# A change to a kernel

A Trainium2 kernel in raw Bass. Each change is traced through the code before it is run; then its result is given, and at the end why.

## The inputs

From the reference program:

~~~python
kernel_name = 'mk_gnn_ffn_d1_gnn_r16_0cce89'
~~~

The reference program's inputs, by name, type and shape:

~~~text
x: float32 [3125, 256]
src: int32 [103125]
dst: int32 [103125]
edge_weight1: float32 [103125, 1]
L0_gnn_mW1: float32 [513, 256]
L0_gnn_mb1: float32 [256]
L0_gnn_ln_g: float32 [256]
L0_gnn_ln_b: float32 [256]
L0_gnn_mW2: float32 [256, 256]
L0_gnn_mb2: float32 [256]
L0_gnn_uW1: float32 [512, 256]
L0_gnn_ub1: float32 [256]
L0_gnn_uW2: float32 [256, 256]
L0_gnn_ub2: float32 [256]
L0_ffn_attention_mask: float32 [8, 1, 1, 256]
L0_ffn_wr: float32 [256, 1]
L0_ffn_br: float32 [1]
L0_ffn_w1: float32 [256, 1024]
L0_ffn_b1: float32 [1024]
L0_ffn_w2: float32 [1024, 256]
L0_ffn_b2: float32 [256]
~~~

## The kernel

This version passes the check below. Parts that the changes do not touch are left out, as marked.

~~~python
from contextlib import ExitStack
import concourse.bass as bass
from concourse import mybir
F32 = mybir.dt.float32
BF16 = mybir.dt.bfloat16
I32 = mybir.dt.int32
I16 = mybir.dt.int16
F32R = mybir.dt.float32r
ALU = mybir.AluOpType
ACT = mybir.ActivationFunctionType
AX_X = mybir.AxisListType.X
P = 128
NODES, D = 3125, 256
EDGES = 103125
NB = 125
BLOCKS = NODES // NB
COLS = 13
SUPERS = 62
EC = SUPERS * COLS
FULL = P - 1
EVEN = FULL // 16 * 16
TAIL = EDGES - FULL * EC
# ... lines 23 to 44 stand in the diff
    mW2, mb2 = io["L0_gnn_mW2"], io["L0_gnn_mb2"]
    uW1, ub1, uW2, ub2 = io["L0_gnn_uW1"], io["L0_gnn_ub1"], io["L0_gnn_uW2"], io["L0_gnn_ub2"]
    wr, br, w1, b1 = io["L0_ffn_wr"], io["L0_ffn_br"], io["L0_ffn_w1"], io["L0_ffn_b1"]
    w2, b2, out = io["L0_ffn_w2"], io["L0_ffn_b2"], io["out"]
    b_table = nc.dram_tensor("b_table", (NODES, D), F32, kind="Internal").ap()
# ... lines 50 to 56 stand in the diff
    with ExitStack() as whole:
        def alloc(stack, name, shape, dt):
            return stack.enter_context(nc.sbuf_tensor(name, shape, dt))
        def semaphore(stack, name):
            return stack.enter_context(nc.semaphore(name))
        h_sb = alloc(whole, "h_sb", [NB, BLOCKS, D], F32)
        identf = alloc(whole, "identf", [P, P], F32)
        exph = alloc(whole, "exph", [P, BLOCKS], F32)
# ... lines 65 to 69 left out
        wts = (alloc(whole, "uw1", [P, 4, D], F32), alloc(whole, "uw2", [P, 2, D], F32),
               alloc(whole, "ub1c", [P, 2], F32), alloc(whole, "ub2b", [P, D], F32), alloc(whole, "wrb", [P, D], F32),
               alloc(whole, "brb", [P, 1], F32))
        edge_mem = ExitStack()
        a_sb = alloc(edge_mem, "a_sb", [P, BLOCKS, 2, D], F32R)
        w2g = alloc(edge_mem, "w2g", [P, 2, D], F32)
        identb = alloc(edge_mem, "identb", [P, P], BF16)
        iota_n = alloc(edge_mem, "iota_n", [P, P], BF16)
        rec = alloc(edge_mem, "rec", [P, TILES, 8], BF16)
        rec_flat = rec[:, :, :].rearrange("p t w -> p (t w)")
# ... lines 80 to 86 stand in the diff
            def sem(name):
                return semaphore(ctx, name)
            a_mem = a_sb[:, :, :, :].rearrange("p b n d -> p (b n d)")
            src_i = a_mem[:, 0:EC].bitcast(I32)
            dst_i = a_mem[:, EC:2 * EC].bitcast(I32)
# ... lines 92 to 113 left out
            upto, jump = lists[:, 2 * BLOCKS:3 * BLOCKS, :], lists[:, 3 * BLOCKS:, :]
            recT = agg_all[:, 0:TG * P * 4].bitcast(BF16).rearrange("p (g r w) -> p g r w", g=TG, w=8)
            we8 = sb("we8", [P, SUPERS, BLOCKS + 1], BF16)
            sm = sb("sm", [P, 2, 2, BLOCKS + 1], F32)
            fresh_b = sb("fresh_b", [P, 2, BLOCKS + 1], F32)
            rows_b = sb("rows_b", [P, 4, BLOCKS], F32)
            dsum = sb("dsum", [P, SUPERS], F32)
# ... lines 121 to 130 stand in the diff
            tri = sb("tri", [P, P], BF16)
            onesb = sb("onesb", [P, P], BF16)
# ... lines 133 to 149 left out
            psX = ctx.enter_context(nc.psum_tensor("psX", [P, 512], F32))
            psV = ctx.enter_context(nc.psum_tensor("psV", [P, 512], F32))
            psK = ctx.enter_context(nc.psum_tensor("psK", [P, 6, 512], F32))
# ... lines 153 to 209 left out
            s_recT = [sem(f"s_recT{g}") for g in range(TG)]
            s_rx = sem("s_rx")
            s_locc = sem("s_locc")
            s_ewc = sem("s_ewc")
# ... lines 214 to 219 stand in the diff
            @block.sync
            def _(sp):
# ... lines 222 to 224 left out
                sp.dma_start(src_i[FULL:P, 0:TAIL], src[FULL * EC:EDGES].rearrange("(p t) -> p t", p=1)).then_inc(s_src, 16)
                sp.dma_start(w_last[WP:P, :], mW1[2 * D:2 * D + 1, :].broadcast_to([P - WP, D])).then_inc(s_last, 16)
# ... lines 227 to 236 left out
                sp.dma_start(rec_d[0:TILES * P, :].rearrange("(p t) w -> p (t w)", p=P),
                             rec[:, 0:TILES, :].rearrange("p t w -> p (t w)")).then_inc(s_zeroed, 16)
# ... lines 239 to 241 left out
                sp.wait_ge(s_scat, 16 * SUPERS)
# ... lines 243 to 253 left out
                sp.wait_ge(s_rows_out, 32 * TG)
# ... lines 255 to 259 left out
            def _(act):
# ... lines 261 to 266 left out
                act.dma_start(ew_f[FULL:P, 0:TAIL], ew[FULL * EC:EDGES, :].rearrange("(p t) a -> p (t a)", p=1)).then_inc(s_edges, 16)
                act.dma_start(dst_i[FULL:P, 0:TAIL], dst[FULL * EC:EDGES].rearrange("(p t) -> p t", p=1)).then_inc(s_edges, 16)
                def cast(i):
                    if i == 1:
                        act.wait_ge(s_edges, 96)
                        nc.scalar.activation(vals[:, :, 1], ew_f[:, :], ACT.Copy).then_inc(s_cast, 1)
                        nc.scalar.activation(g3[:, :], dst_i[:, :], ACT.Copy).then_inc(s_cast, 1)
# ... lines 274 to 276 left out
                    elif i == 6:
                        act.wait_ge(s_planes, 1)
                        nc.scalar.activation(vals[:, :, 2], g1[:, :], ACT.Copy).then_inc(s_cast, 1)
                    elif i == 10:
                        act.wait_ge(s_planes, 3)
                        nc.scalar.activation(vals[:, :, 4], g4[:, :], ACT.Copy).then_inc(s_cast, 1)
                    elif i == 14:
                        act.wait_ge(s_planes, 4)
                        nc.scalar.activation(vals[:, :, 3], g2[:, :], ACT.Copy).then_inc(s_cast, 1)
                for i in range(SUPERS // 2):
                    act.wait_ge(s_totp, i + 1)
                    nc.scalar.activation(tot[:, :, 2 * i:2 * i + 2].rearrange("p b s -> p s b"),
                                         psX[:, 0:2 * BLOCKS].rearrange("p (s b) -> p s b", s=2), ACT.Copy).then_inc(s_tot, 1)
# ... lines 290 to 296 left out
                def weight_rows(b):
                    nc.scalar.activation(a_sb[WP:P, b, :, :], w_parts[WP:P, :, :], ACT.Copy).then_inc(s_wrows, 1)
                def ab_rows(b):
                    act.wait_ge(s_ab, b + 1)
                    act.wait_ge(s_wrows, b + 1)
                    nc.scalar.activation(a_sb[0:NB, b, 0, :], psA[0:NB, 0:D], ACT.Copy).then_inc(s_hi, 1)
                    if b >= 2:
                        act.wait_ge(s_bst[b % 2], 16 * (b // 2))
                    nc.scalar.activation(b_out[:, b % 2, :], psB[0:NB, 0:D], ACT.Copy).then_inc(s_bo, 1)
                def turned(b):
# ... lines 307 to 309 left out
                    nc.scalar.activation(hT[:, b % 2, :, 0:NB], psX[:, 0:2 * P].rearrange(
                        "p (k n) -> p k n", k=2)[:, :, 0:NB], ACT.Copy).then_inc(s_hT, 1)
                def window(s):
# ... lines 313 to 315 left out
                    nc.scalar.activation(recw[:, s % 4, :, 0:PLANES], psK[:, s % 3, 0:PLANES * WIN].rearrange(
                        "p (n w) -> p w n", n=PLANES), ACT.Copy).then_inc(s_recw, 1)
# ... lines 318 to 323 left out
                for s in range(SUPERS):
# ... lines 325 to 333 left out
                    if s == 2 * BLOCKS + 2:
                        act.wait_ge(s_row, 1)
# ... lines 336 to 345 stand in the diff
                    nc.scalar.activation(ew_c[0:n, g, :, :], recT[0:n, g, :, 1:4].rearrange("t r n -> t n r"),
                                         ACT.Copy).then_inc(s_ewc, 1)
                act.wait_ge(s_tbl, 16)
                act.wait_ge(s_rows_in, 16)
            @block.gpsimd
            def _(pool):
# ... lines 352 to 361 left out
                pool.affine_select(out=tri[:, :], in_=onesb[:, :], compare_op=ALU.is_gt, fill=0.0, base=0,
                                   pattern=[[1, P]], channel_multiplier=-1).then_inc(s_pool, 1)
# ... lines 364 to 369 left out
                pool.memset(identf[:, :], 0.0).then_inc(s_pool, 1)
                pool.memset(exph[:, :], -0.5).then_inc(s_pool, 1)
                pool.wait_ge(s_pool, 10)
                pool.affine_select(out=identf[:, :], in_=identf[:, :], compare_op=ALU.not_equal, fill=1.0, base=0,
                                   pattern=[[-1, P]], channel_multiplier=1).then_inc(s_pool, 1)
                pool.wait_ge(s_pool, 11)
                pool.tensor_copy(identb[:, :], identf[:, :]).then_inc(s_pool, 1)
                pool.memset(to_all[:, :], 1.0).then_inc(s_pool, 1)
                pool.wait_ge(s_pool, 13)
                pool.affine_select(out=to_all[:, :], in_=to_all[:, :], compare_op=ALU.is_gt, fill=0.0, base=-(P - 2),
                                   pattern=[[0, P]], channel_multiplier=1).then_inc(s_to_all, 1)
                pool.iota(node_col[:, :], pattern=[[0, 1]], base=1, channel_multiplier=1,
                          allow_small_or_imprecise_dtypes=True).then_inc(s_to_all, 1)
                pool.memset(recw[:, :, :, :], 0.0).then_inc(s_pool, 1)
                pool.iota(k8[:, :], pattern=[[0, 1]], base=0, channel_multiplier=1,
# ... lines 385 to 394 stand in the diff
                    if i == 3:
                        pool.wait_ge(s_cast, 1)
                        pool.tensor_tensor(g1[:, :], ew_f[:, :], vals[:, :, 1], ALU.subtract).then_inc(s_planes, 1)
                    elif i == 5:
                        pool.wait_ge(s_cast, 3)
                        pool.tensor_scalar(g4[:, :], g4[:, :], MAGIC, None, ALU.add).then_inc(s_planes, 1)
                    elif i == 7:
                        pool.wait_ge(s_planes, 2)
                        pool.tensor_scalar(g4[:, :], g4[:, :], -MAGIC, None, ALU.add).then_inc(s_planes, 1)
# ... lines 404 to 406 left out
                    elif i == 15:
                        pool.wait_ge(s_cast, 5)
                        pool.tensor_scalar(g4[:, :], g4[:, :], -64.0, None, ALU.mult).then_inc(s_planes, 1)
# ... lines 410 to 445 left out
                pool.affine_select(out=vals[:, TAIL:EC, 0], in_=vals[:, TAIL:EC, 0], compare_op=ALU.is_gt, fill=0.0,
                                   base=FULL, pattern=[[0, EC - TAIL]], channel_multiplier=-1).then_inc(s_planes, 1)
                pool.wait_ge(s_upto, 1)
                pool.tensor_tensor(upto[:, :, :], upto[:, :, :], tot[:, :, :], ALU.subtract).then_inc(s_jump, 1)
                pool.wait_ge(s_jump, 1)
                pool.wait_ge(s_base, 1)
                pool.tensor_tensor(upto[:, :, :], upto[:, :, :], fresh[:, :, :], ALU.subtract).then_inc(s_jump, 1)
                pool.wait_ge(s_jump, 2)
                pool.tensor_tensor(upto[:, :, :], upto[:, :, :],
                                   rows_b[:, 3, :].unsqueeze(2).broadcast_to([P, BLOCKS, SUPERS]), ALU.add).then_inc(s_jump, 1)
# ... lines 456 to 458 left out
                pool.tensor_copy(jump[:, 0, :], upto[:, 0, :]).then_inc(s_jump, 1)
                pool.tensor_scalar(jump[:, BLOCKS, :], upto[:, BLOCKS - 1, :], -1.0, None, ALU.mult).then_inc(s_jump, 1)
# ... lines 461 to 471 left out
            def _(pe):
# ... lines 473 to 475 left out
                def totals(i):
# ... lines 477 to 479 left out
                    for t in range(0, COLS, 4):
                        mm = pe.matmul(psX[:, 0:2 * BLOCKS].rearrange("p (h b) -> p h b", h=2), onesb[:, :],
                                       four[:, i % 2, :, t, :], start=(t == 0), stop=(t == COLS - 1))
                    mm.then_inc(s_totp, 1)
                def count(i):
                    if i >= 3:
                        pe.wait_ge(s_sel, i - 2)
                    for h in range(2):
                        to = bank(2 * i + h)
                        pe.matmul(to[:, :, :], tri[:, :], eq[:, i % EQR, h, 1:COLS + 1, :], start=True, stop=False)
                        for d in range(1, COLS, 4):
                            mm = pe.matmul(to[:, d:COLS, :], onesb[:, :], four[:, i % 2, h, 0:COLS - d, :],
                                           start=False, stop=False)
                    mm.then_inc(s_cnt, 1)
                def bases(i):
                    pe.wait_ge(s_we, i + 1)
                    for h in range(2):
                        s = 2 * i + h
                        mm = pe.matmul(bank(s)[:, :, :], onesb[:, :],
# ... lines 499 to 512 left out
                for k in range(2):
                    mm = pe.matmul(psC[0:1, 0:D], bcol[:, k:k + 1], w2raw[:, k, :], start=(k == 0), stop=(k == 1))
                mm.then_inc(s_c, 1)
                def turn(b):
# ... lines 517 to 519 left out
                    for k in range(2):
                        mm = pe.transpose(psX[:, k * P:k * P + NB], h_sb[:, b, k * P:(k + 1) * P],
                                          identf[0:NB, 0:NB])
                    mm.then_inc(s_hx, 1)
                def tables(b):
# ... lines 525 to 528 left out
                    for n, to in enumerate((psA, psB)):
                        for k in range(2):
                            mm = pe.matmul(to[0:NB, 0:D], hT[:, b % 2, k, 0:NB], wij[:, k, n * D:(n + 1) * D],
# ... lines 532 to 535 left out
                def route(s):
# ... lines 537 to 539 left out
                    for t in range(COLS):
                        mm = pe.matmul(psK[:, s % 3, 0:PLANES * WIN], or_[:, s % 2, t, :],
# ... lines 542 to 558 left out
                for g in range(TG):
# ... lines 560 to 563 left out
                    for k, plane in enumerate((0, 4, 5)):
                        mm = pe.transpose(psR[:, g % 2, k, 0:n], recT[0:n, g, :, plane], identb[0:n, 0:n])
                    mm.then_inc(s_rx, 1)
            @block.vector
            def _(dve):
                links = [0]
                def link(ins):
                    links[0] += 1
                    ins.then_inc(s_dve, 1)
                    dve.wait_ge(s_dve, links[0])
# ... lines 574 to 591 left out
                def starts(i):
# ... lines 593 to 597 left out
                    V.tensor_tensor_scan(we8[:, 2 * i:2 * i + 2, :].rearrange("p s b -> p (s b)"),
                                         fresh_v,
                                         sm[:, 1, :, :].rearrange("p s b -> p (s b)"), 0.0, ALU.mult, ALU.add).then_inc(s_we, 1)
                    dve.wait_ge(s_we, i + 1)
                def select(i):
                    dve.wait_ge(s_rank, i + 1)
                    k, c = 2 * (i % 3), 2 * COLS
                    V.tensor_tensor(prod[:, :, :].rearrange("p (h t) b -> p h (t b)", h=2),
                                    psK[:, k:k + 2, 0:COLS * BLOCKS],
                                    eq[:, i % EQR, :, 1:COLS + 1, :].rearrange("p h t b -> p h (t b)"),
                                    ALU.mult).then_inc(s_sel, 1)
# ... lines 609 to 632 left out
                V.scalar_tensor_tensor(out=neg[:, :], in0=mv[:, :, 0], scalar=-1.0, in1=rstd[:, :], op0=ALU.mult,
                                       op1=ALU.mult).then_inc(s_rstd1, 1)
                V.tensor_scalar(f1[:, :], f1[:, :], 1.0, None, ALU.add).then_inc(s_f1, 1)
                dve.wait_ge(s_f1, 1)
                V.scalar_tensor_tensor(out=vals[:, :, 0], in0=blk[:, :], scalar=-float(NB), in1=f1[:, :], op0=ALU.mult,
                                       op1=ALU.add).then_inc(s_loc, 1)
                link(V.tensor_scalar(f2[:, :], place[:, :], -(WIN / 2 - 0.5), MAGIC_W, ALU.add, ALU.add))
                link(V.tensor_scalar(f2[:, :], f2[:, :], -MAGIC_W, None, ALU.add))
                link(V.tensor_scalar(r_all[:, :], f2[:, :], 1.0 / WIN, None, ALU.mult))
                link(V.tensor_tensor(q_all[:, :], place[:, :], f2[:, :], ALU.subtract))
                def flat(ap):
# ... lines 644 to 650 stand in the diff
                def targets():
                    dve.wait_ge(s_pool, 19)
                    dve.wait_ge(s_jump, 7)
                    link(V.scalar_tensor_tensor(out=jump[:, :, :], in0=we8[:, :, :].rearrange("p s b -> p b s"),
                                                scalar=k8[:, 0:1], in1=jump[:, :, :], op0=ALU.is_le, op1=ALU.mult))
                    link(V.tensor_reduce(dsum[:, :], jump[:, :, :].rearrange("p b s -> p s b"), AX_X, ALU.add))
                    V.tensor_scalar(dest[:, :], dsum[:, :], k16[:, 0:1], None, ALU.add).then_inc(s_dest, 1)
                def windows(s):
# ... lines 659 to 670 left out
                    V.tensor_tensor(oqv[:, s % 2, :, :, :],
                                    oq.unsqueeze(2).broadcast_to([P, COLS, PLANES, WIN]),
                                    vals[:, own, :].unsqueeze(3).broadcast_to([P, COLS, PLANES, WIN]),
                                    ALU.mult).then_inc(s_or, 1)
                def low(b):
                    dve.wait_ge(s_hi, b + 1)
                    dve.wait_ge(s_wrows, b + 1)
# ... lines 678 to 685 stand in the diff
                    windows(s)
                    b = s // 2
                    if s % 2 and b < BLOCKS:
                        low(b)
                    if s == 4:
                        targets()
                    if s == 2:
                        dve.wait_ge(s_weights, 16 * 7)
                        for k in range(2):
                            V.tensor_scalar(w2g[:, k, :], w2raw[:, k, :], gcol[:, k:k + 1], None, ALU.mult).then_inc(s_w2g, 1)
# ... lines 696 to 712 left out
        with ExitStack() as ctx:
            def sb(name, shape, dt):
                return alloc(ctx, name, shape, dt)
            def sem(name):
                return semaphore(ctx, name)
# ... lines 718 to 720 left out
            ohf = sb("ohf", [P, 2, 2, NB], F32R)
            g_rows = sb("g_rows", [P, RING, 2, D], F32)
            act1 = sb("act1", [P, RING, 2, D], F32)
            normed = sb("normed", [P, 2, 2, D], F32)
            nT = sb("nT", [P, 2, 2, 2, P], F32)
            high = sb("high", [P, 2, 2, D], F32R)
            low = sb("low", [P, 2, 2, D], F32R)
# ... lines 728 to 731 left out
            rstd_e = sb("rstd_e", [P, 2, 6], F32)
            shift = sb("shift", [P, 2, 6], F32)
            small = ctx.enter_context(nc.psum_tensor("small", [P, 512], F32))
            nodes, mean2, moment = small[:, 0:NB], small[:, P:P + 6], small[:, P + 6:P + 12]
# ... lines 736 to 742 stand in the diff
            s_plus_h = sem("s_plus_h")
            s_plus_ub = sem("s_plus_ub")
            s_one = sem("s_one")
            s_gather = [sem(f"s_gather{j}") for j in range(RING)]
# ... lines 747 to 759 left out
            s_nT = sem("s_nT")
# ... lines 761 to 764 left out
            s_ohf = sem("s_ohf")
            s_sum = sem("s_sum")
            s_agg = sem("s_agg")
# ... lines 768 to 770 left out
            def need(eng, sm_, value):
                if not isinstance(value, int) or value > 0:
                    eng.wait_ge(sm_, value)
            def has(t, lag):
                return not isinstance(t, int) or 0 <= t - lag < PAIRS
# ... lines 776 to 778 left out
            def draining(body):
# ... lines 780 to 782 left out
            def _(sp):
                def body(d):
                    for h in range(2):
                        first = d * RING + h * (RING // 2)
                        if not has(first, 0):
                            continue
                        own = bass.ds(2 * first, RING)
                        if not isinstance(d, int):
                            for k in range(h * (RING // 2), (h + 1) * (RING // 2)):
                                sp.wait_ge(s_gather[k], 32 * d)
                            sp.dma_start(idx_ring[:, h, :], idx_all[:, own]).then_inc(s_idx_in[h], 16)
                        need(sp, s_first, first - RING // 2)
                        sp.dma_start(loc_rows[:, h, :, :].rearrange("p t e -> p (t e)"),
                                     loc_d[own, :].rearrange("(a t) e -> a (t e)", a=1).broadcast_to([NB, RING * P])).then_inc(
                            s_loc_in[h], 16)
                        sp.dma_start(ohT[NB:P, h * (RING // 2):(h + 1) * (RING // 2), :, :].bitcast(F32).rearrange(
                            "k t n e -> k (t n) e"), ew_d[own, :, :].rearrange("t k e -> k t e")).then_inc(s_ew_in[h], 16)
# ... lines 800 to 802 left out
                draining(body)
            @block.gpsimd
            def _(pool):
# ... lines 806 to 810 left out
                def slot(t, d, j):
                    if has(t, 0):
                        need(pool, s_act1, t - RING + 1)
                        if not isinstance(d, int) and j % 3 == 0:
                            pool.wait_ge(s_idx_in[j // 3], 16 * (d - PEEL + 1))
                        pool.sem_inc(s_apart_pool, 1)
                        for n in range(2):
                            which = idx_all[:, 2 * t + n:2 * t + n + 1] if isinstance(d, int) else \
                                idx_ring[:, j // 3, 2 * (j % 3) + n:2 * (j % 3) + n + 1]
                            pool.indirect_dma_start(
                                g_rows[:, j, n, :], None, b_table[:, :],
                                bass.IndirectOffsetOnAxis(ap=which, axis=0)).then_inc(s_gather[j], 16)
                    if j % 3 == 0 and has(t, 9):
                        root(d, j)
                def body(d):
                    for j in range(RING):
                        slot(d * RING + j, d, j)
                        if isinstance(d, int) and d == 0 and j == RING - 1:
                            pool.memset(normed[:, :, :, D - 1:D], 1.0).then_inc(s_one, 1)
                            pool.memset(agg_all[:, :], 0.0).then_inc(s_clear, 1)
# ... lines 831 to 833 left out
                draining(body)
# ... lines 835 to 839 left out
                for g in range(BLOCKS // 5):
                    own = slice(5 * g, 5 * g + 5)
                    pool.wait_ge(s_plus_h, g + 1)
                    pool.tensor_tensor(x_sb[:, own, :], x_sb[:, own, :],
                                       wts[3][0:NB, :].unsqueeze(1).broadcast_to([NB, 5, D]), ALU.add).then_inc(s_plus_ub, 1)
            @block.scalar
            def _(act):
                def slot(t, d, j):
                    if has(t, 10):
                        g = (j - 10) // 3
                        act.wait_ge(s_rstd, 2 * d + g + 1)
                        need(act, s_nx, t - 11)
                        for n in range(2):
                            k = 2 * ((j - 10) % 3) + n
                            ins = nc.scalar.activation(normed[:, j % 2, n, 0:D - 1], act1[:, (j - 10) % RING, n, 0:D - 1],
                                                       ACT.Identity, scale=rstd_e[:, g % 2, k:k + 1],
                                                       bias=shift[:, g % 2, k:k + 1])
                        ins.then_inc(s_norm, 1)
                    if has(t, 13):
                        act.wait_ge(s_second, t - 12)
                        need(act, s_sum, t - 14)
                        nc.scalar.activation(high[:, (j - 13) % 2, :, :], ps2[:, (j - 13) % 2, :, :], ACT.Silu).then_inc(s_high, 1)
                    if has(t, 4):
                        act.wait_ge(s_hid, t - 3)
                        need(act, s_norm, t - 9)
                        nc.scalar.activation(act1[:, (j - 4) % RING, :, :], g_rows[:, (j - 4) % RING, :, :],
                                             ACT.Silu).then_inc(s_act1, 1)
                    if has(t, 13):
                        act.wait_ge(s_high, t - 12)
                        nc.scalar.activation(ps2[:, (j - 13) % 2, :, :], ps2[:, (j - 13) % 2, :, :], ACT.Silu).then_inc(s_msg, 1)
                    if has(t, 11):
                        act.wait_ge(s_nx, t - 10)
                        need(act, s_second, t - 12)
                        nc.scalar.activation(nT[:, (j - 11) % 2, :, :, :], psM[:, :, :, :], ACT.Copy).then_inc(s_nT, 1)
                def body(d):
                    for j in range(RING):
                        slot(d * RING + j, d, j)
                def bc(v):
                    return v.rearrange("(a n) -> a n", a=1)
                todo = [(wts[0][:, :, :], uW1.rearrange("(k p) n -> p k n", p=P)),
                        (wts[1][:, :, :], uW2.rearrange("(k p) n -> p k n", p=P)),
                        (wts[2][:, :], ub1.rearrange("(k p) -> p k", p=P)),
                        (wts[3][:, :], bc(ub2).broadcast_to([P, D])),
                        (wts[4][:, :], wr.rearrange("n a -> a n").broadcast_to([P, D])),
# ... lines 884 to 888 left out
                with act.Fori(PEEL, DG) as d:
                    body(d)
                draining(body)
                act.wait_ge(s_late, 16 * len(todo))
# ... lines 893 to 906 stand in the diff
                        if k % 3 == 0:
# ... lines 908 to 915 stand in the diff
                                               start=(part == 0), stop=(part == 1))
                        mm.then_inc(s_first, 1)
                    if has(t, 14):
# ... lines 919 to 928 stand in the diff
                            pe.wait_ge(s_one, 1)
                        pe.wait_ge(s_norm, t - 10)
                        need(pe, s_nT, t - 11)
                        for n in range(2):
                            for q in range(2):
                                mm = pe.transpose(psM[:, n, q, :], normed[:, (j - 11) % 2, n, q * P:(q + 1) * P], identf[:, :])
                        mm.then_inc(s_nx, 1)
                    if has(t, 12):
                        k = (j - 12) % 2
                        pe.wait_ge(s_nT, t - 11)
                        need(pe, s_low, t - 13)
                        for n in range(2):
                            for q in range(2):
                                mm = pe.matmul(ps2[:, k, n, :], nT[:, k, n, q, :], w2g[:, q, :],
                                               start=(q == 0), stop=(q == 1))
                        mm.then_inc(s_second, 1)
                def body(d):
                    prepare(d)
                    for j in range(RING):
                        slot(d * RING + j, d, j)
                filling(body)
                with pe.Fori(PEEL, DG) as d:
                    body(d)
                draining(body)
# ... lines 953 to 973 stand in the diff
                    g, par = (2 * d - 2, 0) if j < 3 else (2 * d - 1, 1)
                    m0, m1 = stat[:, par, :, 0, 1], stat[:, par, :, 1, 1]
                    q0, q1 = stat[:, par, :, 0, 2], stat[:, par, :, 1, 2]
                    done = g * 5
                    if n == 1:
                        dve.wait_ge(s_bn, 3 * g + 3)
                        need(dve, s_norm, 3 * g - 3)
                        need(dve, s_rstd, g)
                        V.tensor_tensor(delta[:, :], m0, m1, ALU.subtract).then_inc(s_var, 1)
                    elif n == 2:
                        V.tensor_tensor(mean2, m0, m1, ALU.add).then_inc(s_var, 1)
                    elif n == 3:
                        V.scalar_tensor_tensor(out=moment, in0=q0, scalar=D * LN_EPS, in1=q1, op0=ALU.add,
                                               op1=ALU.add).then_inc(s_var, 1)
                    elif n == 4:
                        dve.wait_ge(s_var, done + 1)
                        V.scalar_tensor_tensor(out=square[:, :], in0=delta[:, :], scalar=0.25, in1=delta[:, :], op0=ALU.mult,
                                               op1=ALU.mult).then_inc(s_var, 1)
                    else:
                        dve.wait_ge(s_var, done + 4)
                        V.scalar_tensor_tensor(out=var_e[:, par, :], in0=moment, scalar=1.0 / D, in1=square[:, :], op0=ALU.mult,
                                               op1=ALU.add).then_inc(s_var, 1)
                def shifts(t, d, j):
                    if not has(t, 9) or j % 3:
                        return
                    g, par = (2 * d - 3, 1) if j < 3 else (2 * d - 2, 0)
# ... lines 1000 to 1017 stand in the diff
                            dve.wait_ge(s_loc_in[k // 3], 16 * (d + 1 if j >= 1 else d))
# ... lines 1019 to 1029 stand in the diff
                        dve.wait_ge(s_gather[k], 32 * (d + 1 if j >= 2 else d))
                        V.tensor_tensor(g_rows[:, k, :, :], psH[:, j % 2, :, :], g_rows[:, k, :, :],
                                        ALU.add).then_inc(s_hid, 1)
                    if has(t, 4):
                        q = (j - 4) % RING
                        dve.wait_ge(s_act1, t - 3)
                        for n in range(2):
                            ins = V.bn_stats(stat[:, q // 3, 2 * (q % 3) + n, :, :].rearrange("p h w -> p (h w)"),
                                             act1[:, q, n, :])
                        ins.then_inc(s_bn, 1)
                    if has(t, 13):
# ... lines 1041 to 1055 stand in the diff
                alloc(whole, "w2s", [P, HC, D], F32), alloc(whole, "b2b", [P, D], F32))
        node_phase(nc, io, x_v, out_v, x_sb, h_sb, agg, identf, exph, score_d, wts)
def node_phase(nc, io, x_v, out_v, x_sb, h_sb, agg, identf, exph, score_d, wts):
    w1, b1, w2, b2 = io["L0_ffn_w1"], io["L0_ffn_b1"], io["L0_ffn_w2"], io["L0_ffn_b2"]
    with ExitStack() as ctx:
        def sb(name, shape, dt):
            return ctx.enter_context(nc.sbuf_tensor(name, shape, dt))
        def sem(name):
            return ctx.enter_context(nc.semaphore(name))
        def bank(name):
            return ctx.enter_context(nc.psum_tensor(name, [P, 512], F32))
# ... lines 1067 to 1070 left out
        CUT = (0, 320, GN)
# ... lines 1072 to 1114 left out
        s_sum = sem("s_sum_n")
# ... lines 1116 to 1137 left out
        def _(pool):
# ... lines 1139 to 1141 left out
            pool.affine_select(out=tri[:, :], in_=tri[:, :], compare_op=ALU.is_gt, fill=0.0, base=0,
                               pattern=[[-1, NB]], channel_multiplier=1).then_inc(s_con, 1)
# ... lines 1144 to 1197 left out
        def _(pe):
            def turn(g):
                for k in range(GB):
# ... lines 1201 to 1203 left out
                    for q in range(4):
                        from_ = (h_sb, agg)[q // 2]
                        mm = pe.transpose(psX[b % 2][:, q * P:q * P + NB], from_[:, b, (q % 2) * P:(q % 2 + 1) * P],
                                          identf[0:NB, 0:NB])
                    mm.then_inc(s_fx, 1)
            def first(g):
                pe.wait_ge(s_fT, g * GB + GB)
                for f in range(2):
                    for n in range(2):
# ... lines 1213 to 1215 left out
                        for q in range(4):
                            mm = pe.matmul(psU[o % 2][:, 0:CUT[n + 1] - CUT[n]], uw1[:, q, f * P:(f + 1) * P],
                                           fT[:, q, CUT[n]:CUT[n + 1]], start=(q == 0), stop=(q == 3))
                        mm.then_inc(s_u, 1)
            def second(g):
                pe.wait_ge(s_u1, g * 4 + 4)
                for k in range(GB):
# ... lines 1223 to 1225 left out
                    for q in range(2):
                        mm = pe.matmul(psY[b % 2][0:NB, 0:D], u1[:, q, k * NB:(k + 1) * NB], uw2[:, q, :],
# ... lines 1228 to 1236 left out
            def turn2(g):
                pe.wait_ge(s_x2, g + 1)
                for k in range(GB):
# ... lines 1240 to 1242 left out
                    for q in range(2):
                        mm = pe.transpose(psX[b % 2][:, q * P:q * P + NB], h_sb[:, b, q * P:(q + 1) * P], identf[0:NB, 0:NB])
                    mm.then_inc(s_gx, 1)
            def first2(g):
                pe.wait_ge(s_x2T, g * GB + GB)
                for hc in range(HC):
                    for n in range(2):
# ... lines 1250 to 1252 left out
                        for q in range(2):
                            mm = pe.matmul(psU[o % 2][:, 0:CUT[n + 1] - CUT[n]], w1s[:, q, hc * P:(hc + 1) * P],
                                           x2T[:, q, CUT[n]:CUT[n + 1]], start=(q == 0), stop=(q == 1))
                        mm.then_inc(s_f, 1)
            def second2(g):
                pe.wait_ge(s_g, (g + 1) * 2 * HC)
                for k in range(GB):
# ... lines 1260 to 1262 left out
                    for hc in range(HC):
                        mm = pe.matmul(psY[b % 2][0:NB, 0:D], gT[:, hc, k * NB:(k + 1) * NB], w2s[:, hc, :],
# ... lines 1265 to 1275 left out
        def _(dve):
# ... lines 1277 to 1308 left out
            def link(ins):
                links[0] += 1
                ins.then_inc(s_rank, 1)
                dve.wait_ge(s_rank, links[0])
# ... lines 1313 to 1316 left out
            for b in range(BLOCKS):
                lo, hi = b * NB, (b + 1) * NB
# ... lines 1319 to 1336 left out
            for b in range(BLOCKS):
                dve.wait_ge(s_bias, b + 1)
                dve.wait_ge(s_Y, b + 1)
                ins = V.scalar_tensor_tensor(out=x_sb[:, b, :], in0=agg[:, b, :], scalar=coef[:, b:b + 1],
# ... lines 1341 to 1360 left out
~~~

## The check

Each version is built for the chip and then run in the instruction-level simulator with its race detector on. The run must end, and the outputs must be finite and agree with the reference within bounds. A version can fail by a data race, a semaphore race, a deadlock, NaN or inf, wrong values, a read of memory that it has not written, or a refusal by the build. The simulator fills memory that was never written with NaN and refuses most reads of bytes that still belong to an earlier tile. The race detector takes semaphore waits and drains, with what follows from them, as order. Queue order serves between TensorE's matmuls and transposes, except in the row-tile case below; on another engine it does not order a compute instruction's write after an earlier compute instruction's read, whatever the distance. It also counts as data races, when nothing orders them, two engines on one PSUM bank and 32-partition quadrant, reads included; two matmuls from different row tiles of one tiling mode into one bank and quadrant; and two Pool instructions in which different Q7 cores both read or both write the same 16 partitions, the cores being counted from each operand's start partition. A wait on an engine's compute instruction covers its earlier compute instructions. Most reads of SBUF or PSUM bytes last written under another tensor's name are refused, padding included.

## Change 1, to the kernel above

~~~diff
--- before.py
+++ after.py
@@ -23,22 +23,24 @@
 WIN = 16
 PLANES = 6
 RING = 6
-TILES = (EDGES + BLOCKS * (WIN - 1 + P - 1)) // P
-TILES += TILES % 2
-PAIRS = TILES // 2
+PAIRS = (EDGES + BLOCKS * (WIN - 1 + 2 * P - 1)) // (2 * P)
+TILES = 2 * PAIRS
+PG = -(-PAIRS // P)
 TG = -(-TILES // P)
 ROWS = TILES * P + P * WIN + P
 DG = PAIRS // RING
 EQR = 4
 LAST = 15
 PEEL = 3
+SPAN = 4
 H = 1024
 HC = H // P
 TOPK = int(0.5 * NODES) - 1
 LN_EPS = 1e-5
 MAGIC = 12582912.0
+assert (DG - PEEL) % SPAN == 0 and PAIRS % 3 == 0
 assert NODES == NB * BLOCKS and 0 < TAIL <= EC and (COLS * P + BLOCKS * (WIN - 1)) // WIN <= P
-MAGIC_W, MAGIC_P = MAGIC * WIN, MAGIC * P
+MAGIC_W, MAGIC_P = MAGIC * WIN, MAGIC * 2 * P
 def build(nc, io):
     x, src, dst, ew = io["x"], io["src"], io["dst"], io["edge_weight1"]
     mW1, mb1, ln_g, ln_b = io["L0_gnn_mW1"], io["L0_gnn_mb1"], io["L0_gnn_ln_g"], io["L0_gnn_ln_b"]
@@ -50,7 +52,7 @@
     rec_d = nc.dram_tensor("rec_d", (ROWS, 8), BF16, kind="Internal").ap()
     loc_d = nc.dram_tensor("loc_d", (TG * P, P), BF16, kind="Internal").ap()
     ew_d = nc.dram_tensor("ew_d", (TG * P, 3, P), F32, kind="Internal").ap()
-    tile_block_d = nc.dram_tensor("tile_block_d", (TG, P), I32, kind="Internal").ap()
+    pair_block_d = nc.dram_tensor("pair_block_d", (PG, P), I32, kind="Internal").ap()
     score_d = nc.dram_tensor("score_d", (BLOCKS, NB), F32, kind="Internal").ap()
     x_v = x.rearrange("(b p) d -> p b d", p=NB)
     out_v = out.rearrange("(b p) d -> p b d", p=NB)
@@ -80,7 +82,7 @@
         loc_e = rec_flat[:, 0:TILES]
         idx_all = rec_flat[:, TILES:3 * TILES].bitcast(I32)
         node_col = alloc(edge_mem, "node_col", [P, 1], F32)
-        tile_block = alloc(edge_mem, "tile_block", [1, TG * P], I32)
+        pair_block = alloc(edge_mem, "pair_block", [1, PG * P], I32)
         with ExitStack() as ctx:
             def sb(name, shape, dt):
                 return alloc(ctx, name, shape, dt)
@@ -121,10 +123,10 @@
             dest = sb("dest", [P, SUPERS], I32)
             k8 = sb("k8", [P, 1], F32)
             k16 = sb("k16", [P, 1], F32)
-            tid = sb("tid", [P, TG], F32)
-            tb_c = sb("tb_c", [P, TG, BLOCKS], F32)
-            tb_f = sb("tb_f", [P, TG], F32)
-            tb_i = sb("tb_i", [P, TG], I32)
+            tid = sb("tid", [P, PG], F32)
+            tb_c = sb("tb_c", [P, PG, BLOCKS], F32)
+            tb_f = sb("tb_f", [P, PG], F32)
+            tb_i = sb("tb_i", [P, PG], I32)
             or_ = sb("or_", [P, 2, COLS, P], BF16)
             oqv = sb("oqv", [P, 2, COLS, PLANES, WIN], BF16)
             recw = sb("recw", [P, 4, WIN, 8], BF16)
@@ -214,6 +216,7 @@
             s_rows_out = sem("s_rows_out")
             s_rec = sem("s_rec")
             s_tb = sem("s_tb")
+            s_tid = sem("s_tid")
             s_tbd = sem("s_tbd")
             s_tbl = sem("s_tbl")
             block = ctx.enter_context(nc.Block())
@@ -336,10 +339,10 @@
                         act.wait_ge(s_centred, 2)
                         act.dma_start(w2g[P - 1:P, 1, :], rowf[0:1, :]).then_inc(s_rows_in, 16)
                         act.wait_ge(s_tb, 1)
-                        act.dma_start(tile_block_d.rearrange("g p -> p g"), tb_i[:, :],
+                        act.dma_start(pair_block_d.rearrange("g p -> p g"), tb_i[:, :],
                                       allow_slow_non_contiguous=True).then_inc(s_tbd, 16)
                         act.wait_ge(s_tbd, 16)
-                        act.dma_start(tile_block[:, :], tile_block_d.rearrange("(a g) p -> a (g p)", a=1)).then_inc(s_tbl, 16)
+                        act.dma_start(pair_block[:, :], pair_block_d.rearrange("(a g) p -> a (g p)", a=1)).then_inc(s_tbl, 16)
                 for g in range(TG):
                     n = min(P, TILES - g * P)
                     act.wait_ge(s_recT[g], 16)
@@ -385,10 +388,11 @@
                           allow_small_or_imprecise_dtypes=True).then_inc(s_pool, 1)
                 pool.iota(k16[:, :], pattern=[[0, 1]], base=0, channel_multiplier=WIN,
                           allow_small_or_imprecise_dtypes=True).then_inc(s_pool, 1)
-                pool.iota(tid[:, :], pattern=[[P * P, TG]], base=0, channel_multiplier=P,
+                pool.iota(tid[:, :], pattern=[[P * P, PG]], base=0, channel_multiplier=P,
                           allow_small_or_imprecise_dtypes=True).then_inc(s_pool, 1)
                 pool.memset(onesf[:, :], 1.0).then_inc(s_pool, 1)
                 pool.wait_ge(s_pool, 18)
+                pool.tensor_scalar(tid[:, :], tid[:, :], 2.0, None, ALU.mult).then_inc(s_tid, 1)
                 pool.tensor_scalar(k8[:, :], k8[:, :], 0.125, None, ALU.mult).then_inc(s_pool, 1)
                 pool.memset(rec[:, :, :], 0.0).then_inc(s_zero, 1)
                 def plane(i):
@@ -644,7 +648,7 @@
                     return ap.rearrange("p b s -> p (b s)")
                 link(V.tensor_tensor_scan(flat(upto[:, :, :]), flat(fresh[:, :, :]), flat(tot[:, :, :]), 0.0,
                                           ALU.mult, ALU.add))
-                link(V.tensor_scalar(rows_b[:, 0, :], upto[:, :, SUPERS - 1], WIN - 1 + P / 2 - 0.75, MAGIC_P, ALU.add, ALU.add))
+                link(V.tensor_scalar(rows_b[:, 0, :], upto[:, :, SUPERS - 1], WIN - 1 + P - 0.75, MAGIC_P, ALU.add, ALU.add))
                 link(V.tensor_scalar(rows_b[:, 1, :], rows_b[:, 0, :], -MAGIC_P, None, ALU.add))
                 link(V.tensor_tensor_scan(rows_b[:, 2, :], rows_b[:, 1, :], rows_b[:, 1, :], 0.0, ALU.add, ALU.bypass))
                 V.tensor_tensor(rows_b[:, 3, :], rows_b[:, 2, :], rows_b[:, 1, :], ALU.subtract).then_inc(s_upto, 1)
@@ -678,8 +682,9 @@
                     V.tensor_tensor(a_sb[0:NB, b, 1, :], psA[0:NB, 0:D], a_sb[0:NB, b, 0, :],
                                     ALU.subtract).then_inc(s_abf, 1)
                 windows(0)
-                link(V.tensor_tensor(tb_c[:, :, :], rows_b[:, 2, :].unsqueeze(1).broadcast_to([P, TG, BLOCKS]),
-                                     tid[:, :].unsqueeze(2).broadcast_to([P, TG, BLOCKS]), ALU.is_le))
+                dve.wait_ge(s_tid, 1)
+                link(V.tensor_tensor(tb_c[:, :, :], rows_b[:, 2, :].unsqueeze(1).broadcast_to([P, PG, BLOCKS]),
+                                     tid[:, :].unsqueeze(2).broadcast_to([P, PG, BLOCKS]), ALU.is_le))
                 link(V.tensor_reduce(tb_f[:, :], tb_c[:, :, :], AX_X, ALU.add))
                 V.tensor_scalar(tb_i[:, :], tb_f[:, :], BLOCKS - 1.0, None, ALU.min).then_inc(s_tb, 1)
                 for s in range(1, SUPERS):
@@ -736,7 +741,7 @@
             psH = ctx.enter_context(nc.psum_tensor("psH", [P, 2, 2, D], F32))
             psM = ctx.enter_context(nc.psum_tensor("psM", [P, 2, 2, P], F32))
             ps2 = ctx.enter_context(nc.psum_tensor("ps2", [P, 2, 2, D], F32))
-            psG = ctx.enter_context(nc.psum_tensor("psG", [P, 2, 2, D], F32))
+            psG = ctx.enter_context(nc.psum_tensor("psG", [P, 2, 2 * D], F32))
             s_idx_in = [sem("s_idx_in0"), sem("s_idx_in1")]
             s_clear = sem("s_clear")
             s_xin = sem("s_xin")
@@ -893,14 +898,14 @@
                 act.wait_ge(s_xin, 16)
             @block.tensor
             def _(pe):
-                regs = [pe.alloc_register(f"pe_block{n}") for n in range(2 * RING)]
+                regs = [pe.alloc_register(f"pe_block{n}") for n in range(RING)]
                 def prepare(d):
-                    lo = d * 2 * RING - 4
-                    n0, n1 = 0, 2 * RING
+                    lo = d * RING - 2
+                    n0, n1 = 0, RING
                     if isinstance(lo, int):
-                        n0, n1 = max(-lo, 0), min(n1, TILES - lo)
+                        n0, n1 = max(-lo, 0), min(n1, PAIRS - lo)
                     if n1 > n0:
-                        pe.reg_load(regs[n0:n1], tile_block[0:1, bass.ds(lo + n0, n1 - n0)])
+                        pe.reg_load(regs[n0:n1], pair_block[0:1, bass.ds(lo + n0, n1 - n0)])
                 def slot(t, d, j):
                     if has(t, 2):
                         k = (j - 2) % RING
@@ -908,8 +913,8 @@
                             pe.wait_ge(s_ew_in[k // 3], 16 * (d + 1 if j >= 2 else d))
                         pe.wait_ge(s_ohT, t - 1)
                         need(pe, s_hid, t - 3)
+                        b = pe.snap(regs[j], min_val=0, max_val=BLOCKS - 1)
                         for n in range(2):
-                            b = pe.snap(regs[2 * j + n], min_val=0, max_val=BLOCKS - 1)
                             for part in range(2):
                                 rows = a_sb[:, bass.ds(b, 1), part, :].rearrange("p a n -> p (a n)")
                                 mm = pe.matmul(psH[:, j % 2, n, :], ohT[:, k, n, :], rows,
@@ -919,10 +924,10 @@
                         k = (j - 14) % 2
                         pe.wait_ge(s_low, t - 13)
                         pe.wait_ge(s_ohf, t - 13)
-                        need(pe, s_agg, 2 * t - 30)
+                        need(pe, s_agg, t - 15)
                         for n in range(2):
-                            pe.matmul(psG[0:NB, k, n, :], ohf[:, k, n, :], high[:, k, n, :], start=True, stop=False)
-                            mm = pe.matmul(psG[0:NB, k, n, :], ohf[:, k, n, :], low[:, k, n, :], start=False, stop=True)
+                            pe.matmul(psG[0:NB, k, 0:D], ohf[:, k, n, :], high[:, k, n, :], start=(n == 0), stop=False)
+                            mm = pe.matmul(psG[0:NB, k, 0:D], ohf[:, k, n, :], low[:, k, n, :], start=False, stop=(n == 1))
                         mm.then_inc(s_sum, 1)
                     if has(t, 11):
                         if isinstance(t, int) and t == 11:
@@ -953,21 +958,20 @@
             @block.vector
             def _(dve):
                 V = nc.vector
-                regs = [dve.alloc_register(f"dve_block{n}") for n in range(2 * RING)]
-                def prepare(d):
-                    lo = d * 2 * RING - 2 * LAST
-                    n0, n1 = 0, 2 * RING
+                regs = [dve.alloc_register(f"dve_block{n}") for n in range(SPAN * RING)]
+                def prepare(d, bodies):
+                    lo = d * RING - LAST
+                    n0, n1 = 0, bodies * RING
                     if isinstance(lo, int):
-                        n0, n1 = max(-lo, 0), min(n1, TILES - lo)
+                        n0, n1 = max(-lo, 0), min(n1, PAIRS - lo)
                     if n1 > n0:
-                        dve.reg_load(regs[n0:n1], tile_block[0:1, bass.ds(lo + n0, n1 - n0)])
-                def add(t, j, n):
-                    b = dve.snap(regs[2 * j + n], min_val=0, max_val=BLOCKS - 1)
+                        dve.reg_load(regs[n0:n1], pair_block[0:1, bass.ds(lo + n0, n1 - n0)])
+                def add(t, j, i):
+                    b = dve.snap(regs[i * RING + j], min_val=0, max_val=BLOCKS - 1)
                     room = agg[:, bass.ds(b, 1), :].rearrange("p a n -> p (a n)")
-                    if n == 0:
-                        dve.wait_ge(s_sum, t - LAST + 1)
-                    need(dve, s_agg, 2 * (t - LAST) + n)
-                    V.tensor_tensor(room, psG[0:NB, (j - LAST) % 2, n, :], room, ALU.add).then_inc(s_agg, 1)
+                    dve.wait_ge(s_sum, t - LAST + 1)
+                    need(dve, s_agg, t - LAST)
+                    V.tensor_tensor(room, psG[0:NB, (j - LAST) % 2, 0:D], room, ALU.add).then_inc(s_agg, 1)
                 def variance(t, d, j, n):
                     if not has(t, 7) or j % 3 != 1:
                         return
@@ -1000,18 +1004,14 @@
                     dve.wait_ge(s_root, g + 1)
                     V.scalar_tensor_tensor(out=shift[:, par, :], in0=mean2, scalar=-0.5, in1=rstd_e[:, par, :],
                                            op0=ALU.mult, op1=ALU.mult).then_inc(s_rstd, 1)
-                def slot(t, d, j):
+                def slot(t, d, j, i):
                     if isinstance(t, int) and t == LAST:
                         dve.wait_ge(s_clear, 1)
-                    shifts(t, d, j)
                     if has(t, LAST):
-                        add(t, j, 0)
+                        add(t, j, i)
                     variance(t, d, j, 1)
                     variance(t, d, j, 2)
                     variance(t, d, j, 3)
-                    if has(t, LAST):
-                        add(t, j, 1)
-                    variance(t, d, j, 4)
                     if has(t, 1):
                         k = (j - 1) % RING
                         if k % 3 == 0:
@@ -1019,11 +1019,13 @@
                         need(dve, s_first, t - RING)
                         V.tensor_scalar(ohT[0:NB, k, :, :].rearrange("p n e -> p (n e)"), loc_rows[:, k // 3, k % 3, :],
                                         node_col[0:NB, 0:1], None, ALU.is_equal).then_inc(s_ohT, 1)
-                    variance(t, d, j, 5)
+                    variance(t, d, j, 4)
                     if has(t, 13):
                         V.tensor_tensor(ohf[:, (j - 13) % 2, :, :], nodes.unsqueeze(1).broadcast_to([P, 2, NB]),
                                         loc_e[:, bass.ds(2 * t - 26, 2)].unsqueeze(2).broadcast_to([P, 2, NB]),
                                         ALU.is_equal).then_inc(s_ohf, 1)
+                    variance(t, d, j, 5)
+                    shifts(t, d, j)
                     if has(t, 2):
                         k = (j - 2) % RING
                         dve.wait_ge(s_first, t - 1)
@@ -1041,15 +1043,18 @@
                         dve.wait_ge(s_msg, t - 12)
                         V.tensor_tensor(low[:, (j - 13) % 2, :, :], ps2[:, (j - 13) % 2, :, :], high[:, (j - 13) % 2, :, :],
                                         ALU.subtract).then_inc(s_low, 1)
+                def bodies(d, count):
+                    prepare(d, count)
+                    for i in range(count):
+                        for j in range(RING):
+                            slot((d + i) * RING + j, d + i, j, i)
                 def body(d):
-                    prepare(d)
-                    for j in range(RING):
-                        slot(d * RING + j, d, j)
+                    bodies(d, 1)
                 V.tensor_copy(nodes, iota_n[:, 1:NB + 1]).then_inc(s_nodes, 1)
                 dve.wait_ge(s_nodes, 1)
                 filling(body)
-                with dve.Fori(PEEL, DG) as d:
-                    body(d)
+                with dve.Fori(0, (DG - PEEL) // SPAN) as e:
+                    bodies(e * SPAN + PEEL, SPAN)
                 draining(body)
         edge_mem.close()
         wts += (alloc(whole, "w1s", [P, 2, H], F32), alloc(whole, "b1c", [P, HC], F32),
~~~

### Trace

1. Hunks in order.
- Constants: `PAIRS` now pads blocks to 2·P rows; new `PG`, `SPAN = 4`, an assert; `MAGIC_P = MAGIC * 2 * P`.
- `pair_block_d` (PG, P) and `pair_block` [1, PG·P] replace the tile tables; `tid`, `tb_c`, `tb_f`, `tb_i` shrink to PG.
- New semaphore `s_tid`; ACT's two DMAs are renamed.
- Pool: iota of `tid` over PG; new `tensor_scalar` doubling `tid`, incrementing `s_tid`.
- DVE: new rounding constant for `rows_b[:, 0, :]`; a wait on `s_tid` before `tb_c`.
- `psG` becomes [P, 2, 2·D].
- PE: RING registers, one `snap` per pair; `s_agg` wait `t - 15`; four matmuls in one group into `psG[0:NB, k, 0:D]`.
- DVE: SPAN·RING registers, one `add` per pair, `variance(4)`, `variance(5)` and `shifts` moved, loop unrolled four bodies.

2. Constants. Before: (103125 + 25·142)//128 = 833, TILES 834, PAIRS 417, DG 69. After: (103125 + 25·270)//256 = 109875//256 = 429; TILES 858, PG 4, TG 7 as before, DG = 71, with 3 pairs left over as before (417 − 414, 429 − 426). The assert: 68 % 4 = 0, 429 % 3 = 0. `rec` grows 24·16 = 384 bytes per partition; `pair_block` shrinks from 3584 to 2048 bytes. `psG` stays 4 KiB, two banks, one per k. The loop runs e = 0..16, d = 3..70, the same range as `Fori(PEEL, DG)`.

3. Rounding. `MAGIC_P` = 1.5·2^31, where fp32 spacing is 256. The value x + 15 + 127.25 rounded to a multiple of 256: for x + 15 = 256 it is 383.25, giving 256; for 257 it is 384.25, giving 512. That is the ceiling to 256, at most x + 270 per block, so the total is at most 109875 and, as a multiple of 256, at most 429·256. Every block starts on a pair boundary, so both tiles of a pair share one block.

4. `tid`. The iota gives 128p + 16384g; doubled, 256·(p + 128g), the first row of pair 128g + p, matching `"g p -> p g"`. Is the iota complete before the doubling? The printed Pool counts: `wait_ge(s_pool, 13)` after `to_all`, then `recw` 14, `k8` 15, `k16` 16, `tid` 17, `onesf` 18. `pool.wait_ge(s_pool, 18)` covers it. The doubling increments only `s_tid`, so the `k8` multiply is still increment 19 for `dve.wait_ge(s_pool, 19)`. `dve.wait_ge(s_tid, 1)` orders the reader. The following `k8` op touches another tensor.

5. Register indices. PE at slot t, j uses pair t − 2: `regs[j]` holds `pair_block[d*RING - 2 + j]`, equal to t − 2. DVE: `regs[i*RING + j]` holds index d·6 − 15 + 6i + j = t − 15. First loop trip: lo = 3, indices 3..26; last: d = 67, lo = 387, up to 410, inside 512. In draining, `min(n1, PAIRS - lo)` clips to 428. A 24-register allocation and a 24-wide `reg_load` are new; the Trainium skill does not say how many registers an engine has, so this stays a build risk with no printed line deciding it.

6. `psG`. Pair u = t − 14 goes to bank u % 2; first matmul `start=True`, the other three accumulate over the same 256 columns. The previous reader of that bank is the add of pair u − 2, after which `s_agg` = u − 1 = t − 15; `need(pe, s_agg, t - 15)` matches. DVE adds pair v = t − 15 after `s_sum >= v + 1`, bank `(j - LAST) % 2`, the parity of v since RING is even. `need(dve, s_agg, t - LAST)` waits for the add of v − 1, ordering successive writes of `room`. PE then writes the other bank, which avoids the collision that the Trainium skill's "PSUM — Partial Sum Buffer" describes per bank and quadrant.

7. `variance(4)` and `(5)`. Step 4 waits `s_var >= done + 1` for `delta`; step 5 waits `done + 4` for `moment` and `square`. The five increments keep their order 1..5, so the counts hold. `variance` runs at j = 1, 4 and `shifts` at j = 0, 3, never in the same slot.

8. The moved `shifts`: does `mean2` still get read before the next group overwrites it? `shifts` at t = 9 (d = 1, j = 3, g = 0) reads `mean2` and increments `s_rstd` to 1. At t = 10 (j = 4, g = 1), `variance(1)` does `need(dve, s_rstd, g)` = 1 before `variance(2)` writes `mean2`. For j = 0, shifts g = 2d − 3 gives `s_rstd` = 2d − 2; j = 1 has g = 2d − 2 and waits for exactly that. The write-after-read is closed by a wait, whatever the position of `shifts` in its slot. The read after write is closed by `s_root`, if `root` waits on `s_var`; `root` is left out, and it is unchanged.

9. Does the later `shifts` make a cycle? Before it in slot t now stand `add`, `ohT`, `ohf`. `add` needs PE slot t − 1's sum (`s_sum >= t - 14`), which needs `s_low`, `s_ohf` from DVE slot t − 2 and `s_agg` from slot t − 2. `ohT` needs `s_first >= t - 6`, long done. `shifts` needs Pool's `root` at slot t, which follows `need(pool, s_act1, t - 5)` from ACT slot t − 2. ACT needs `s_rstd` at slot t + 1 (t = 10: `2*d + g + 1` = 1). After `shifts`, DVE waits `s_first >= t - 1` (PE slot t: `s_ohT >= t - 1`, `s_hid >= t - 3`, DVE slot t − 1), `s_act1 >= t - 3` and `s_msg >= t - 12` (ACT slot t, which needs `s_rstd` only from an earlier slot, `s_hid >= t - 3`, and `s_sum >= t - 14`). No wait reaches forward to a later DVE instruction.

10. `shift[:, par]` overwrite. Shifts g writes parity g % 2, last read by ACT's normalisations of group g − 2, pairs up to 3g − 4. `variance(1)` of group g, two slots earlier, waited `s_norm >= 3g - 3`, which covers them.

11. New neighbours on DVE. `ohf` writes slot (t − 13) % 2, last read by PE's sum for pair t − 15; the `add` at the start of the slot waited `s_sum >= t - 14`, which includes it. For t = 13, 14 no earlier reader exists. `small` is touched only by DVE in the printed lines (`nodes`, `mean2`, `moment`). The removed second `add` took with it only a wait on `s_agg`, which guarded `agg`; `s_agg` now counts one per pair on both sides.

12. Left-out lines (`filling`, `draining`, lines 835 to 839 before the `x_sb` additions, the `s_plus_h` producer) may hold final counts; they are not printed. The draining lengths depend on the 3 leftover pairs, unchanged by step 2. `idx_all` and `loc_e` scale with TILES; SP's `own` ends at tile 2·426 + 5 = 857.

13. Weighing. No fault follows from the printed lines. The riskiest new access is PE's overwrite of `psG[0:NB, k, 0:D]` against the DVE add two pairs earlier, closed by `need(pe, s_agg, t - 15)`; next is `mean2`, closed by `need(dve, s_rstd, g)`. The residual risk is a build refusal over 24 registers or a stale count in unprinted lines. The forecast is a pass.

Verdict before the run: it passes the check (chance of passing: 66 in 100).

### Result

The version passed the check.

## Why change 1 passed

A near version failed with a data race:

~~~text
PsumBankConflict: PSUM bank conflict (core 0): PE WRITE(psG) and the earlier DVE READ(psG) both use PSUM bank 7, partitions 0-31, and nothing orders them: the earlier instruction is DVE instruction #578 and engine PE is only synchronized with DVE instructions through #577.
Prior Instruction I-6219 : DVE TensorTensor out=[dt.float32@agg_set:R[DVE_tmp_6224][[6400, 125], [1, 256]]] in=[dt.float32@psG_set:[[512, 125], [1, 256]], dt.float32@agg_set:R[DVE_tmp_6224][[6400, 125], [1, 256]]] op=AluOpType.add  update:S[s_agg]++1
[cut]
~~~

From that version to this one (the hunks that bear on the fault; 2 others are left out):

~~~diff
--- before.py
+++ after.py
@@ -740,7 +740,7 @@
             nodes, mean2, moment = small[:, 0:NB], small[:, P:P + 6], small[:, P + 6:P + 12]
             psH = ctx.enter_context(nc.psum_tensor("psH", [P, 2, 2, D], F32))
-            psM = ctx.enter_context(nc.psum_tensor("psM", [P, 2, 2, 2, P], F32))
+            psM = ctx.enter_context(nc.psum_tensor("psM", [P, 2, 2, P], F32))
             ps2 = ctx.enter_context(nc.psum_tensor("ps2", [P, 2, 2, D], F32))
-            psG = ctx.enter_context(nc.psum_tensor("psG", [P, 2, D], F32))
+            psG = ctx.enter_context(nc.psum_tensor("psG", [P, 2, 2 * D], F32))
             s_idx_in = [sem("s_idx_in0"), sem("s_idx_in1")]
             s_clear = sem("s_clear")
@@ -927,6 +927,6 @@
                         need(pe, s_agg, t - 15)
                         for n in range(2):
-                            pe.matmul(psG[0:NB, k, :], ohf[:, k, n, :], high[:, k, n, :], start=(n == 0), stop=False)
-                            mm = pe.matmul(psG[0:NB, k, :], ohf[:, k, n, :], low[:, k, n, :], start=False, stop=(n == 1))
+                            pe.matmul(psG[0:NB, k, 0:D], ohf[:, k, n, :], high[:, k, n, :], start=(n == 0), stop=False)
+                            mm = pe.matmul(psG[0:NB, k, 0:D], ohf[:, k, n, :], low[:, k, n, :], start=False, stop=(n == 1))
                         mm.then_inc(s_sum, 1)
                     if has(t, 11):
@@ -972,5 +972,5 @@
                     dve.wait_ge(s_sum, t - LAST + 1)
                     need(dve, s_agg, t - LAST)
-                    V.tensor_tensor(room, psG[0:NB, (j - LAST) % 2, :], room, ALU.add).then_inc(s_agg, 1)
+                    V.tensor_tensor(room, psG[0:NB, (j - LAST) % 2, 0:D], room, ALU.add).then_inc(s_agg, 1)
                 def variance(t, d, j, n):
                     if not has(t, 7) or j % 3 != 1:
~~~

The weakest place is `psG`, written by PE for pair t − 14 while DVE adds pair t − 15. `need(pe, s_agg, t - 15)` orders PE only after the add of pair t − 16, the previous reader of the same slot k; the add of the other slot may still be running. That holds only if the two slots lie in different banks. `[P, 2, 2 * D]` in F32 gives each slot 512 values, 2 KiB, a whole bank, of which `psG[0:NB, k, 0:D]` uses half. The passing kernel before the change had the same stride through `[P, 2, 2, D]`.

The near version declared `psG` as `[P, 2, D]`: both slots, 1 KiB each, share one bank. The message shows the result: "PE WRITE(psG) and the earlier DVE READ(psG) both use PSUM bank 7, partitions 0-31", with PE synchronized through #577 and the read at #578, the add I-6219 that increments `s_agg`. It is likely the add of pair t − 15, one beyond the wait. The deciding rule comes from the message and from the Trainium skill's "PSUM — Partial Sum Buffer": two engines on one bank and quadrant collide even at disjoint columns, with an error status and wrong data on trn2. The simulator pass says nothing about the chip; not run there.

The trace in hindsight. The forecast was right. Step 6 decided it, with step 2's "two banks, one per k": it matched `need(pe, s_agg, t - 15)` to the add of pair u − 2 and noted that PE otherwise writes the other bank. Step 9 is loose in one count: `s_hid >= t - 3` is reached in DVE slot t − 2, not t − 1, which leaves its argument intact. Step 8 rested on the left-out `root` waiting on `s_var`, and step 12 on the unprinted `filling`, `draining` and final counts. The result settles the doubt of step 5: the build accepts 24 DVE registers and the 24-wide `reg_load`. It also shows that no stale count in the unprinted lines made the check fail.

To carry over. When a change shrinks a double-buffered PSUM slot below 512 fp32 values, check that the slot stride still puts each slot in its own 2 KiB bank, since a wait for the reader two slots back leaves the reader of the other slot unordered.
